# A change to a kernel

A Trainium2 kernel in raw Bass. Each change is traced through the code before it is run; then its result is given, and at the end why.

## The inputs

From the reference program:

~~~python
kernel_name = 'mk_xattn_seq_d2_seqx_r8_d480f5'
~~~

The reference program's inputs, by name, type and shape:

~~~text
x: float32 [8, 256, 128]
ctx_1024: float32 [8, 256, 128]
fside_1x16xSxS2_0: float32 [1, 16, 256, 256]
mask_BxSxS2_bk1: bool [8, 256, 256]
mask_BxSxS2_bk0: bool [8, 256, 256]
L0_xattn_attn_2d_bias: float32 [1, 16, 256, 256]
L0_xattn_sa_wq: float32 [128, 128]
L0_xattn_sa_bq: float32 [128]
L0_xattn_sa_wk: float32 [128, 128]
L0_xattn_sa_bk: float32 [128]
L0_xattn_sa_wv: float32 [128, 128]
L0_xattn_sa_bv: float32 [128]
L0_xattn_sa_wo: float32 [128, 128]
L0_xattn_sa_bo: float32 [128]
L0_xattn_sa_g: float32 [128]
L0_xattn_sa_b: float32 [128]
L0_xattn_ca_wq: float32 [128, 128]
L0_xattn_ca_bq: float32 [128]
L0_xattn_ca_wk: float32 [128, 128]
L0_xattn_ca_bk: float32 [128]
L0_xattn_ca_wv: float32 [128, 128]
L0_xattn_ca_bv: float32 [128]
L0_xattn_ca_wo: float32 [128, 128]
L0_xattn_ca_bo: float32 [128]
L0_xattn_ca_g: float32 [128]
L0_xattn_ca_b: float32 [128]
L0_xattn_ff_w1: float32 [128, 512]
L0_xattn_ff_b1: float32 [512]
L0_xattn_ff_w2: float32 [512, 128]
L0_xattn_ff_b2: float32 [128]
L0_xattn_ff_g: float32 [128]
L0_xattn_ff_b: float32 [128]
L1_xattn_qn_w: float32 [128]
L1_xattn_qn_b: float32 [128]
L1_xattn_cn_w: float32 [128]
L1_xattn_cn_b: float32 [128]
L1_xattn_n2_w: float32 [128]
L1_xattn_n2_b: float32 [128]
L1_xattn_q_w: float32 [128, 128]
L1_xattn_kv_w: float32 [128, 256]
L1_xattn_proj_w: float32 [128, 128]
L1_xattn_proj_b: float32 [128]
L1_xattn_fc1_w: float32 [128, 512]
L1_xattn_fc1_b: float32 [512]
L1_xattn_fc2_w: float32 [512, 128]
L1_xattn_fc2_b: float32 [128]
~~~

## The kernel

This version passes the check below. Parts that the changes do not touch are left out, as marked.

~~~python
import concourse.bass as bass
from concourse import mybir
from contextlib import ExitStack
B, S, D, H, F = 8, 256, 128, 16, 512
P = 128
HD = D // H
NT = S // P
HG = 4
NG = H // HG
PARTS = 4
EPS = 1e-5
MASKED = -2.0 ** 100
SCALE = {"A": float(D) ** -0.5, "C": float(D) ** -0.5, "L": float(HD) ** -0.5}
WEIGHTS = ["Aq", "Ak", "Av", "Cq", "Ck", "Cv", "Ao", "Co", "Lq", "Lk", "Lv", "Lo"]
W_FF = {"w1": 12 * D, "w2": 12 * D + F, "fc1": 12 * D + 2 * F, "fc2": 12 * D + 3 * F}
W_COLS = 12 * D + 4 * F
COLUMN = {"Aq": 0, "Ak": 1, "Cq": 2, "Ck": 3, "b1": 4, "fc1_b": 8}
N_COLUMN = 12
VECTORS = ["Av_b", "Cv_b", "Ao_b", "Co_b", "Lo_b", "ln_A_g", "ln_A_b", "ln_C_g", "ln_C_b", "ln_F_g", "ln_F_b",
           "ln_Q_g", "ln_Q_b", "ln_K_g", "ln_K_b", "ln_N_g", "ln_N_b", "ff_b2", "fc2_b"]
LEAD_S, LEAD_M, LEAD_E = 3, 2, 1
S_BANKS, T_BANKS = 3, 2
COPY_ON_DVE = (1, 3)
STEPS = {
    "first": {2: [("v", "C", 1, 0), ("qk", "C", 1, 0)], 4: [("sel", "C", 1, 0), ("sel", "C", 1, 1)],
              6: [("sel", "C", 1, 2), ("sel", "C", 1, 3)], 7: [("fin", "A", 1, 0)], 11: [("fin", "A", 1, 1)],
              12: [("ready", "C", 1, 0)], 15: [("fin", "A", 1, 2)]},
    "C": {3: [("fin", "A", 0, 3)], 4: [("oT", "A", 0, 0)], 5: [("oproj", "A", 0, 0)],
          6: [("v", "A", 1, 0), ("qk", "A", 1, 0)], 7: [("fin", "C", 0, 0)], 8: [("sel", "A", 1, 0), ("sel", "A", 1, 1)],
          9: [("sel", "A", 1, 2), ("sel", "A", 1, 3)], 11: [("fin", "C", 0, 1)],
          12: [("maskA", "A", 1, 0), ("ready", "A", 1, 0)], 15: [("fin", "C", 0, 2)]},
    "L": {3: [("fin", "C", 0, 3)], 4: [("oT", "C", 0, 0), ("resA", "A", 1, 0)], 5: [("oproj", "C", 0, 0)],
          6: [("v", "C", 1, 0), ("qk", "C", 1, 0)], 7: [("fin", "L", -1, 0)], 8: [("sel", "C", 1, 0), ("sel", "C", 1, 1)],
          9: [("ffT", "F", 0, 0)], 10: [("ff1", "F", 0, 0), ("ff1", "F", 0, 1)], 11: [("fin", "L", -1, 1)],
          12: [("sel", "C", 1, 2), ("sel", "C", 1, 3)], 13: [("ff2", "F", 0, 0)],
          15: [("fin", "L", -1, 2), ("ready", "C", 1, 0)]},
    "A": {1: [("lnK", "K", 0, 0)], 3: [("fin", "L", -1, 3)], 4: [("oT", "L", -1, 0), ("lnQ", "Q", 0, 0)],
          5: [("oproj", "L", -1, 0)], 6: [("resL", "L", 0, 0)], 7: [("fin", "A", 1, 0)], 8: [("lT", "L", 0, 0)],
          9: [("v", "L", 0, 0), ("qk", "L", 0, 0)], 11: [("fin", "A", 1, 1), ("sel", "L", 0, 0), ("sel", "L", 0, 1)],
          12: [("sel", "L", 0, 2), ("sel", "L", 0, 3), ("maskL", "L", 0, 0)],
          15: [("fin", "A", 1, 2), ("ready", "L", 0, 0)]},
}
NO_PSUM = ("maskA", "maskL", "resA", "resL", "lnK", "lnQ", "ready")
PREPARE = [("v", 0), ("qk", 0), ("sel", 0), ("sel", 1), ("sel", 2), ("sel", 3)]
def stages(kind, i, h):
    known = isinstance(i, int)
    return [(s, j, i + d, p) for s, j, d, p in STEPS[kind].get(h, []) if not known or 0 <= i + d < B]
def number_stage_banks():
    found, before = {}, [0, 0]
    def segment(uses):
        for n, use in enumerate(uses):
            found[use] = (n % 2, before[n % 2])
            before[n % 2] += 1
    def of(kind, i):
        return [u for h in range(H) for u in stages(kind, i, h) if u[0] not in NO_PSUM]
    segment([(s, "A", 0, p) for s, p in PREPARE] + of("first", -1) + of("C", 0) + of("L", 0) + of("A", 0))
    for i in range(1, B - 1):
        segment(of("C", i) + of("L", i) + of("A", i))
    segment(of("C", B - 1) + of("L", B - 1) + of("A", B - 1) + of("L", B) + of("A", B))
    return found
USES = number_stage_banks()
def two_layers(nc: bass.Bass, t_x, t_xT, t_c, t_cT, t_mask_a, t_mask_l, t_bias_a, t_bias_c, t_weights, t_columns,
               t_vectors, t_select, t_identity, t_out):
    f32, f32r, bf16, u8 = mybir.dt.float32, mybir.dt.float32r, mybir.dt.bfloat16, mybir.dt.uint8
    ALU, ACT = mybir.AluOpType, mybir.ActivationFunctionType
    with ExitStack() as ctx:
        def sb(name, shape, dt=f32):
            return ctx.enter_context(nc.sbuf_tensor(name, shape, dt))
        def bank(name):
            return ctx.enter_context(nc.psum_tensor(name, [P, 512], f32))
        def sem(name):
            return ctx.enter_context(nc.semaphore(name))
        bias = {"A": sb("bias_a", [P, H, NT, S]), "C": sb("bias_c", [P, H, NT, S])}
        q_stack = {j: sb(f"q_stack_{j}", [P, NG, S], f32r) for j in "ACL"}
        k_stack = {j: sb(f"k_stack_{j}", [P, NG, S], f32r) for j in "ACL"}
        values = {j: sb(f"values_{j}", [P, NT, H, 32]) for j in "ACL"}
        neg_scores = sb("neg_scores", [P, 4, NT, S])
        neg_max_a = sb("neg_max_a", [P, NT, H])
        neg_max_cl = sb("neg_max_cl", [P, NT, H])
        probs = sb("probs", [P, 2, NT, S])
        probsT = sb("probsT", [P, 2, HG, NT, S])
        headsT = sb("headsT", [P, 2, S])
        sums = sb("sums", [P, NT, HG])
        inverse = sb("inverse", [P, NT, HG])
        attended = {j: sb(f"attended_{j}", [P, NT, D]) for j in "ACL"}
        attendedT = sb("attendedT", [P, S])
        qk_plain = sb("qk_plain", [P, 2, S])
        qk_high = sb("qk_high", [P, 2, S], f32r)
        qk_low = sb("qk_low", [P, 2, S], f32r)
        weights = sb("weights", [P, W_COLS])
        columns = sb("columns", [P, N_COLUMN])
        vectors = sb("vectors", [P, len(VECTORS), D])
        select = sb("select", [P, PARTS, NG, P], f32r)
        identity = sb("identity", [P, P])
        identity16 = sb("identity16", [P, P], bf16)
        xT, cT = sb("xT", [P, S]), sb("cT", [P, S])
# ... lines 97 to 107 left out
        ffT = sb("ffT", [P, S])
        hiddenT = sb("hiddenT", [P, F // P, S])
        lT = sb("lT", [P, 2, S])
        x2 = sb("x2", [P, B, NT, D])
        def vec(name):
            return vectors[:, VECTORS.index(name), :]
        def vec2(name):
            return vectors[:, VECTORS.index(name):VECTORS.index(name) + 1, :].broadcast_to([P, NT, D])
        def weight(name):
            n = WEIGHTS.index(name)
            return weights[:, n * D:(n + 1) * D]
        score_bank = [bank(f"score_bank{n}") for n in range(S_BANKS)]
        turn_bank = [bank(f"turn_bank{n}") for n in range(T_BANKS)]
        head_bank = bank("head_bank")
# ... lines 122 to 128 left out
        heads_ready = sem("heads_ready")
        heads_copied = sem("heads_copied")
# ... lines 131 to 152 left out
        LN_STEPS = {k: 3 * NT + (2 if k == "F" else 1) for k in "ACFQKN"}
        LN_PARTS = {k: 4 if k in "AN" else 3 for k in "ACFQKN"}
        def wait(eng, semaphore, value):
            if not isinstance(value, int) or value > 0:
                eng.wait_ge(semaphore, value)
        def settle(eng, value):
            if not isinstance(value, int):
                eng.nop(nofuse=True)
        OFFSET = {(s, j, p): d for kind in "CLA" for u in STEPS[kind].values() for s, j, d, p in u}
        def normalised(eng, k, b, plus=0):
            wait(eng, ln_done[k], b * LN_PARTS[k] + (3 + plus))
        def use_of(stage, job, b, part):
            if isinstance(b, int):
                return USES[(stage, job, b, part)]
            b2 = 2 + OFFSET[(stage, job, part)]
            at, first = USES[(stage, job, b2, part)]
            _, second = USES[(stage, job, b2 + 1, part)]
            return at, b * (second - first) + (first - b2 * (second - first))
        def stage_taken(eng, stage, job, b, part):
            at, before = use_of(stage, job, b, part)
            wait(eng, stage_read[at], before + 1)
        def stage_full(eng, stage, job, b, part):
            at, before = use_of(stage, job, b, part)
            wait(eng, stage_filled[at], before + 1)
            return stage_bank[at], stage_read[at]
        def stage_free(eng, stage, job, b, part):
            at, before = use_of(stage, job, b, part)
            wait(eng, stage_read[at], before)
            return stage_bank[at], stage_filled[at]
        PER = 3 * H
        def times(t, per=1, plus=0):
            i, c = t
            return i * (PER * per) + (c * per + plus)
        def copies(t, on_dve):
            i, c = t
            mine = [h for h in range(HG) if (h in COPY_ON_DVE) == on_dve]
            return i * (PER // HG * len(mine)) + (c // HG * len(mine) + sum(h <= c % HG for h in mine))
        def group(t):
            i, c = t
            return i * (PER // HG) + c // HG
        def later(t, n):
            return t[0], t[1] + n
        def run_jobs(eng, warm, step):
            def slot(kind, i, job, b, t0, prev, nxt):
                for h in range(H):
                    step(h, kind, i, job, b, t0, prev, nxt)
            warm("A", 0, (0, 0))
            slot("first", -1, "A", 0, (0, 0), None, ("C", 0, (0, 16)))
            slot("C", 0, "C", 0, (0, 16), ("A", (0, 0)), None)
            slot("L", 0, None, 0, None, ("C", (0, 16)), None)
            warm("A", 1, (0, 32))
            slot("A", 0, "A", 1, (0, 32), None, ("C", 1, (1, 0)))
            with eng.Fori(1, B - 1) as i:
                slot("C", i, "C", i, (i, 0), ("A", (i, -16)), ("L", i - 1, (i, 16)))
                slot("L", i, "L", i - 1, (i, 16), ("C", (i, 0)), ("A", i + 1, (i, 32)))
                slot("A", i, "A", i + 1, (i, 32), ("L", (i, 16)), ("C", i + 1, (i, 48)))
            z = B - 1
            slot("C", z, "C", z, (z, 0), ("A", (z, -16)), ("L", z - 1, (z, 16)))
            slot("L", z, "L", z - 1, (z, 16), ("C", (z, 0)), None)
            slot("A", z, None, 0, None, ("L", (z, 16)), None)
            warm("L", z, (z, 32))
            slot("L", z + 1, "L", z, (z, 32), None, None)
            slot("A", z + 1, None, 0, None, ("L", (z, 32)), None)
        def ahead(h, lead, job, b, t0, nxt):
            if job is None:
                return None
            if h + lead < H:
                return job, b, h + lead, later(t0, h + lead)
            if nxt is None:
                return None
            return nxt[0], nxt[1], h + lead - H, later(nxt[2], h + lead - H)
        block = ctx.enter_context(nc.Block())
        @block.sync
        def _(sp):
            for_w = weights[:, 0:6 * D]
            sp.dma_start(xT[:], t_xT[0]).then_inc(load["xT"], 16)
            sp.dma_start(for_w, t_weights[:, 0:6 * D]).then_inc(constants, 16)
            sp.dma_start(columns[:], t_columns).then_inc(constants, 16)
            sp.dma_start(probsT[:, 0, :, :, :].rearrange("p a b c -> p (a b c)"), t_select).then_inc(constants, 16)
            sp.dma_start(identity[:], t_identity).then_inc(constants, 16)
            sp.dma_start(vectors[:], t_vectors.rearrange("(a n) d -> a n d", a=1)
                         .broadcast_to([P, len(VECTORS), D])).then_inc(constants, 16)
            sp.dma_start(mask_a8[:], t_mask_a[0].rearrange("(t p) k -> p t k", p=P)).then_inc(load["mask_a"], 16)
            sp.dma_start(cT[:], t_cT[0]).then_inc(load["cT"], 16)
            for j, source in (("A", t_bias_a), ("C", t_bias_c)):
                for g in range(NG):
                    for h in range(g * HG, g * HG + HG):
                        sp.dma_start(bias[j][:, h, :, :], source[h].rearrange("(t p) k -> p t k", p=P))\
                            .then_inc(bias_in[j][g], 16)
                if j == "A":
                    sp.dma_start(x_tok[:], t_x[0].rearrange("(t p) d -> p t d", p=P)).then_inc(load["x"], 16)
                    sp.dma_start(weights[:, 6 * D:], t_weights[:, 6 * D:]).then_inc(late_weights, 16)
            def load_batch(i, more):
                if more:
                    wait(sp, split_done["C"], i * 2 + 2)
                    settle(sp, i)
                    sp.dma_start(xT[:], t_xT[i + 1]).then_inc(load["xT"], 16)
                    wait(sp, mask_ready["A"], i + 1)
                    settle(sp, i)
                    sp.dma_start(mask_a8[:], t_mask_a[i + 1].rearrange("(t p) k -> p t k", p=P))\
                        .then_inc(load["mask_a"], 16)
                    wait(sp, res_ready["A"], i + 1)
                    settle(sp, i)
                    sp.dma_start(x_tok[:], t_x[i + 1].rearrange("(t p) d -> p t d", p=P)).then_inc(load["x"], 16)
                    sp.dma_start(cT[:], t_cT[i + 1]).then_inc(load["cT"], 16)
                wait(sp, ln_steps["K"], i * LN_STEPS["K"])
                settle(sp, i)
                sp.dma_start(c_tok[:], t_c[i].rearrange("(t p) d -> p t d", p=P)).then_inc(load["c"], 16)
                wait(sp, mask_ready["L"], i * 1)
                settle(sp, i)
                sp.dma_start(mask_l8[:], t_mask_l[i].rearrange("(t p) k -> p t k", p=P)).then_inc(load["mask_l"], 16)
            load_batch(0, True)
            with sp.Fori(1, B - 1) as i:
                load_batch(i, True)
            load_batch(B - 1, False)
            with sp.Fori(0, B) as b:
                sp.wait_ge(results_ready, b + 1)
                settle(sp, b)
                sp.dma_start(t_out[b].rearrange("(t p) d -> p t d", p=P), x2[:, b, :, :]).then_inc(stored, 16)
            sp.wait_ge(stored, B * 16)
        @block.tensor
        def _(pe):
            def scores(job, b, h, t):
                g, j = h // HG, h % HG
                out = score_bank[t[1] % S_BANKS]
                if h == 0 and job == "A":
                    wait(pe, mask_ready["A"], b + 1)
                wait(pe, maxima_ready, times(t, NT, -NT * (S_BANKS - 1)))
                if job == "A":
                    pe.matmul(out[:], identity16[:], mask_a[:].rearrange("p t k -> p (t k)"), start=True, stop=False,
                              skip_group_check=True)
                for qt in range(NT):
                    last = pe.matmul(out[:, qt * S:(qt + 1) * S],
                                     q_stack[job][32 * j:32 * j + 32, g, qt * P:(qt + 1) * P],
                                     k_stack[job][32 * j:32 * j + 32, g, :], start=job != "A", stop=True,
                                     skip_group_check=True)
                last.then_inc(scores_ready, 1)
            def turn(h, t):
                out = turn_bank[h % T_BANKS]
                before = later(t, -T_BANKS)
                wait(pe, copied_dve if before[1] % HG in COPY_ON_DVE else copied_act,
                     copies(before, before[1] % HG in COPY_ON_DVE))
                wait(pe, exps_ready, times(t, NT, NT))
                for qt in range(NT):
                    for kt in range(NT):
                        last = pe.transpose(out[:, kt * S + qt * P:kt * S + (qt + 1) * P],
                                            probs[:, h % 2, qt, kt * P:(kt + 1) * P], identity[:])
                last.then_inc(turned, 1)
            def weigh_values(job, g, t):
                n = g % 2
                for on_dve in (False, True):
                    wait(pe, copied_dve if on_dve else copied_act, copies(t, on_dve))
                wait(pe, heads_copied, group(t))
                for kt in range(NT):
                    for j in range(HG):
                        last = pe.matmul(head_bank[32 * j:32 * j + 32, n * S:(n + 1) * S],
                                         values[job][:, kt, g * HG + j, :], probsT[:, n, j, kt, :],
                                         start=kt == 0, stop=kt == NT - 1, skip_group_check=True)
                last.then_inc(heads_ready, 1)
            def dense(use, t_fin):
                stage, job, b, part = use
                if stage == "ready":
                    stage_taken(pe, "v", job, b, 0)
                    for n in range(4):
                        stage_taken(pe, "sel", job, b, n)
                if stage in NO_PSUM:
                    return
                if stage == "fin":
                    wait(pe, heads_copied, group(t_fin) + 1)
                elif stage == "oT":
                    if isinstance(b, int) and b == 0:
                        pe.wait_ge(late_weights, 16)
                    stage_taken(pe, "fin", job, b, 3)
                elif stage == "oproj":
                    stage_taken(pe, "oT", job, b, 0)
                elif stage == "qk" and job == "L":
                    stage_taken(pe, "lT", job, b, 0)
                elif stage == "v" and job != "L":
                    source = "xT" if job == "A" else "cT"
                    wait(pe, load[source], b * 16 + 16)
                elif stage == "sel":
                    wait(pe, split_done[job], b * 2 + 2)
                elif stage == "v" and job == "L":
                    stage_taken(pe, "lT", job, b, 0)
                elif stage == "lT":
                    normalised(pe, "K", b)
                    normalised(pe, "Q", b)
                elif stage == "ffT":
                    normalised(pe, "C", b)
                elif stage == "ff1":
                    stage_taken(pe, "ffT", job, b, 0)
                elif stage == "ff2":
                    stage_taken(pe, "ff1", job, b, 0)
                    stage_taken(pe, "ff1", job, b, 1)
                out, filled = stage_free(pe, *use)
                if stage == "fin":
                    for qt in range(NT):
                        last = pe.transpose(out[:, qt * P:(qt + 1) * P], headsT[:, part % 2, qt * P:(qt + 1) * P],
                                            identity[:])
                elif stage == "oT":
                    for qt in range(NT):
                        last = pe.transpose(out[:, qt * P:(qt + 1) * P], attended[job][:, qt, :], identity[:])
                elif stage == "oproj":
                    for qt in range(NT):
                        last = pe.matmul(out[:, qt * D:(qt + 1) * D], attendedT[:, qt * P:(qt + 1) * P],
                                         weight(job + "o"), start=True, stop=True)
                elif stage == "qk":
                    q_in = lT[:, 0, :] if job == "L" else xT[:]
                    k_in = {"A": xT[:], "C": cT[:], "L": lT[:, 1, :]}[job]
                    pe.matmul(out[:, 0:S], weight(job + "q"), q_in, start=True, stop=True)
# ... lines 363 to 386 left out
                elif stage == "ff2":
                    last = from_hidden(out, "w2")
                last.then_inc(filled, 1)
            def hidden(out, w, part):
                for n in range(2):
                    at = W_FF[w] + (2 * part + n) * P
                    last = pe.matmul(out[:, n * S:(n + 1) * S], weights[:, at:at + P], ffT[:], start=True, stop=True)
                return last
            def from_hidden(out, w):
                for qt in range(NT):
                    for c in range(F // P):
                        at = W_FF[w] + c * D
                        last = pe.matmul(out[:, qt * D:(qt + 1) * D], hiddenT[:, c, qt * P:(qt + 1) * P],
                                         weights[:, at:at + D], start=c == 0, stop=c == F // P - 1)
                return last
            def warm(job, b, t0):
                for h in range(LEAD_S):
                    scores(job, b, h, later(t0, h))
            def step(h, kind, i, job, b, t0, prev, nxt):
                far = ahead(h, LEAD_S, job, b, t0, nxt)
                if far:
                    scores(*far)
                if job:
                    turn(h, later(t0, h))
                if h == 1 and prev:
                    weigh_values(prev[0], NG - 1, later(prev[1], H - 1))
                elif h % HG == 1 and h > 1 and job:
                    g = h // HG - 1
                    weigh_values(job, g, later(t0, g * HG + HG - 1))
                for use in stages(kind, i, h):
                    t_fin = later(prev[1], H - 1) if use[0] == "fin" and h == 3 and prev else \
                        later(t0, (h // HG - 1) * HG) if job and h > 3 else None
                    if use[0] == "fin" and t_fin is None:
                        continue
                    dense(use, t_fin)
            pe.wait_ge(constants, 5 * 16)
            pe.wait_ge(const_steps, 4)
            pe.wait_ge(pads_ready, 6)
            for stage, part in PREPARE + [("ready", 0)]:
                dense((stage, "A", 0, part), None)
            run_jobs(pe, warm, step)
            def turn_rows(b):
                normalised(pe, "N", b)
                wait(pe, rows_copied, b)
                for qt in range(NT):
                    last = pe.transpose(score_bank[0][:, qt * P:(qt + 1) * P], normed["A"][:, qt, :], identity[:])
                last.then_inc(rows_turned, 1)
            def feed_forward(b, more):
                wait(pe, rows_copied, b + 1)
                for n in range(2):
                    wait(pe, gelus_ready, b * 2 + (n - 1))
                    hidden(stage_bank[n], "fc1", n).then_inc(hidden_ready, 1)
                if more:
                    turn_rows(b + 1)
                wait(pe, gelus_ready, b * 2 + 2)
                wait(pe, results_ready, b)
                from_hidden(score_bank[1], "fc2").then_inc(out_ready, 1)
# ... lines 444 to 449 left out
        def _(dve):
# ... lines 451 to 465 left out
            def copy_turned(h, t):
                n = (h // HG) % 2
                wait(dve, turned, times(t, 1, 1))
                wait(dve, heads_ready, group(t) - 1)
                dve.tensor_copy(probsT[:, n, h % HG, :, :].rearrange("p a b -> p (a b)"), turn_bank[h % T_BANKS][:])\
                    .then_inc(copied_dve, 1)
            def layer_norm(k, b, source, first=0):
                done, n = ln_steps[k], b * LN_STEPS[k] + first
                for qt in range(NT):
                    dve.bn_stats(out=stats[k][:, qt, :], in_=source(qt)).then_inc(done, 1)
                for qt in range(NT):
                    dve.wait_ge(done, n + 1 + qt)
                    settle(dve, b)
                    dve.bn_aggr(out=mean_var[k][:, qt, :], in_=stats[k][:, qt, :]).then_inc(done, 1)
                dve.wait_ge(done, n + 2 * NT)
                dve.tensor_scalar(mean_var[k][:, :, 1], mean_var[k][:, :, 1], EPS, None, ALU.add).then_inc(done, 1)
                to = normed["A"] if k == "N" else normed[k]
                for qt in range(NT):
                    dve.scalar_tensor_tensor(out=to[:, qt, :], in0=source(qt), scalar=mean_var[k][:, qt, 0:1],
                                             in1=vec(f"ln_{k}_g"), op0=ALU.subtract, op1=ALU.mult).then_inc(done, 1)
            def dense(use, t_fin):
                stage, job, b, part = use
                if stage == "fin":
                    source, read = stage_full(dve, *use)
                    rows = source[:, 0:NT * P].rearrange("p (t j c) -> p t j c", t=NT, j=HG)
                    steps = group(t_fin) * 2
                    if job == "A":
                        dve.scalar_tensor_tensor(out=sums[:], in0=neg_max_a[:, :, part * HG:(part + 1) * HG],
                                                 scalar=-MASKED / 2, in1=rows[:, :, :, HD], op0=ALU.is_lt,
                                                 op1=ALU.mult).then_inc(fin_steps, 1)
                    else:
                        dve.tensor_copy(sums[:], rows[:, :, :, HD]).then_inc(fin_steps, 1)
                    dve.wait_ge(fin_steps, steps + 1)
                    dve.reciprocal(inverse[:], sums[:]).then_inc(fin_steps, 1)
                    dve.wait_ge(fin_steps, steps + 2)
                    to = attended[job][:, :, part * HG * HD:(part + 1) * HG * HD].rearrange("p t (j c) -> p t j c", j=HG)
                    dve.tensor_tensor(to, rows[:, :, :, 0:HD], inverse[:].unsqueeze(3).broadcast_to([P, NT, HG, HD]),
                                      op=ALU.mult).then_inc(read, 1)
                elif stage == "oproj":
                    source, read = stage_full(dve, *use)
                    rows = source[:, 0:NT * D].rearrange("p (t d) -> p t d", t=NT)
                    if job == "L":
                        wait(dve, res_ready["L"], b + 1)
                        dve.tensor_tensor(x2[:, b, :, :], rows, residual["L"][:], op=ALU.add).then_inc(read, 1)
                    else:
                        if job == "A":
                            wait(dve, res_ready["A"], b + 1)
                        else:
                            normalised(dve, "A", b, 1)
                        dve.tensor_tensor(summed[:], rows, residual[job][:], op=ALU.add).then_inc(read, 1)
                        stage_taken(dve, *use)
                        layer_norm(job, b, lambda qt: summed[:, qt, :])
                elif stage == "qk":
                    stage_taken(dve, *use)
                    dve.tensor_copy(qk_high[:], qk_plain[:]).then_inc(split_done[job], 1)
                    dve.wait_ge(split_done[job], b * 2 + 1)
                    dve.tensor_tensor(qk_low[:], qk_plain[:], qk_high[:].bitcast(f32), op=ALU.subtract)\
                        .then_inc(split_done[job], 1)
                elif stage == "sel" and part % 2 == 1:
                    source, read = stage_full(dve, *use)
                    to = (q_stack if part // 2 == 0 else k_stack)[job]
                    dve.tensor_copy(to[:, 2:4, :].rearrange("p g s -> p (g s)"), source[:]).then_inc(read, 1)
                elif stage == "v" and job != "L":
                    source, read = stage_full(dve, *use)
# ... lines 530 to 533 left out
                elif stage == "ff2":
                    source, read = stage_full(dve, *use)
                    rows = source[:, 0:NT * D].rearrange("p (t d) -> p t d", t=NT)
                    dve.tensor_tensor(ff_out[:], rows, vec2("ff_b2"), op=ALU.add).then_inc(read, 1)
                    stage_taken(dve, *use)
                    normalised(dve, "C", b)
                    dve.scalar_tensor_tensor(out=summed[:], in0=ff_out[:], scalar=0.0, in1=normed["C"][:],
                                             op0=ALU.max, op1=ALU.add).then_inc(ln_steps["F"], 1)
# ... lines 542 to 547 left out
                elif stage == "lnK":
                    dve.wait_ge(load["c"], b * 16 + 16)
                    layer_norm("K", b, lambda qt: c_tok[:, qt, :])
            def warm(job, b, t0):
                for h in range(LEAD_M):
                    maximum(job, b, h, later(t0, h))
            def step(h, kind, i, job, b, t0, prev, nxt):
                far = ahead(h, LEAD_M, job, b, t0, nxt)
                if far:
                    maximum(*far)
                if job and h % HG in COPY_ON_DVE:
                    copy_turned(h, later(t0, h))
                for use in stages(kind, i, h):
                    t_fin = later(prev[1], H - 1) if use[0] == "fin" and h == 3 and prev else \
                        later(t0, (h // HG - 1) * HG) if job and h > 3 else None
                    if use[0] == "fin" and t_fin is None:
                        continue
                    dense(use, t_fin)
            dve.wait_ge(constants, 5 * 16)
            dve.tensor_copy(select[:].rearrange("p a g c -> p (a g c)"),
                            probsT[:, 0, :, :, :].rearrange("p a b c -> p (a b c)")).then_inc(const_steps, 1)
            dve.tensor_copy(identity16[:], identity[:]).then_inc(const_steps, 1)
            for job in "AC":
                at = COLUMN[job + "q"]
                dve.tensor_scalar(columns[:, at:at + 1], columns[:, at:at + 1], SCALE[job], None, ALU.mult)\
                    .then_inc(const_steps, 1)
            for stage, part in PREPARE:
                dense((stage, "A", 0, part), None)
            run_jobs(dve, warm, step)
            def norm_rows(b):
                wait(dve, rows_copied, b)
                layer_norm("N", b, lambda qt: x2[:, b, qt, :])
            def add_result(b):
                normalised(dve, "N", b, 1)
                wait(dve, out_ready, b + 1)
                dve.tensor_tensor(x2[:, b, :, :], score_bank[1][:, 0:NT * D].rearrange("p (t d) -> p t d", t=NT),
                                  residual["A"][:], op=ALU.add).then_inc(results_ready, 1)
# ... lines 585 to 593 left out
        def _(act):
            def exponentials(h, t, job):
                least = neg_max_a if job == "A" else neg_max_cl
                wait(act, turned, times(t, 1, -1))
                for qt in range(NT):
                    wait(act, maxima_ready, times(t, NT, qt + 1))
                    act.activation(probs[:, h % 2, qt, :], neg_scores[:, h % 4, qt, :], ACT.Exp,
                                   bias=least[:, qt, h:h + 1], scale=-1.0).then_inc(exps_ready, 1)
            def copy_turned(h, t):
                n = (h // HG) % 2
                wait(act, turned, times(t, 1, 1))
                wait(act, heads_ready, group(t) - 1)
                act.activation(probsT[:, n, h % HG, :, :].rearrange("p a b -> p (a b)"), turn_bank[h % T_BANKS][:],
                               ACT.Copy).then_inc(copied_act, 1)
            def copy_heads(t, g):
                n = g % 2
                wait(act, heads_ready, group(t) + 1)
                act.activation(headsT[:, n, :], head_bank[:, n * S:(n + 1) * S], ACT.Copy).then_inc(heads_copied, 1)
            def dense(use):
                stage, job, b, part = use
                if stage == "qk":
                    source, read = stage_full(act, *use)
                    if job == "L":
                        act.activation(qk_plain[:, 0, :], source[:, 0:S], ACT.Copy, scale=SCALE[job])
                        act.activation(qk_plain[:, 1, :], source[:, S:2 * S], ACT.Copy).then_inc(read, 1)
                    else:
                        at = COLUMN[job + "q"]
                        act.activation(qk_plain[:, 0, :], source[:, 0:S], ACT.Identity, bias=columns[:, at:at + 1],
                                       scale=SCALE[job])
                        act.activation(qk_plain[:, 1, :], source[:, S:2 * S], ACT.Identity,
                                       bias=columns[:, at + 1:at + 2]).then_inc(read, 1)
                elif stage == "sel" and part % 2 == 0:
                    source, read = stage_full(act, *use)
                    to = (q_stack if part // 2 == 0 else k_stack)[job]
                    act.activation(to[:, 0:2, :].rearrange("p g s -> p (g s)"), source[:], ACT.Copy).then_inc(read, 1)
                elif stage == "v" and job == "L":
                    source, read = stage_full(act, *use)
                    act.activation(values[job][:, :, :, 0:HD],
                                   source[:, 0:NT * D].rearrange("p (t h c) -> p t h c", t=NT, h=H), ACT.Copy)\
                        .then_inc(read, 1)
                elif stage in ("oT", "ffT"):
                    source, read = stage_full(act, *use)
                    act.activation((attendedT if stage == "oT" else ffT)[:], source[:, 0:S], ACT.Copy).then_inc(read, 1)
                elif stage == "lT":
                    source, read = stage_full(act, *use)
                    act.activation(lT[:].rearrange("p a s -> p (a s)"), source[:], ACT.Copy).then_inc(read, 1)
                elif stage == "ff1":
                    source, read = stage_full(act, *use)
                    hidden(source, part, ACT.Relu, "b1").then_inc(read, 1)
            def hidden(source, part, func, bias_name):
                for n in range(2):
                    c = 2 * part + n
                    at = COLUMN[bias_name] + c
                    last = act.activation(hiddenT[:, c, :], source[:, n * S:(n + 1) * S], func,
                                          bias=columns[:, at:at + 1])
                return last
            def warm(job, b, t0):
                exponentials(0, t0, job)
            def step(h, kind, i, job, b, t0, prev, nxt):
                far = ahead(h, LEAD_E, job, b, t0, nxt)
                if far:
                    exponentials(far[2], far[3], far[0])
                if job and h % HG not in COPY_ON_DVE:
                    copy_turned(h, later(t0, h))
                if h == 2 and prev:
                    copy_heads(later(prev[1], H - 1), NG - 1)
                elif h % HG == 2 and h > 2 and job:
                    copy_heads(later(t0, (h // HG - 1) * HG), h // HG - 1)
                for use in stages(kind, i, h):
                    dense(use)
# ... lines 664 to 668 left out
            def copy_rows(b):
                wait(act, rows_turned, b + 1)
                act.activation(ffT[:], score_bank[0][:, 0:S], ACT.Copy).then_inc(rows_copied, 1)
            def gelus(b):
                for n in range(2):
                    wait(act, hidden_ready, b * 2 + (n + 1))
                    hidden(stage_bank[n], n, ACT.Gelu, "fc1_b").then_inc(gelus_ready, 1)
# ... lines 676 to 681 left out
        def _(pool):
            def normalise(k, b):
                to = normed["A"] if k == "N" else normed[k]
                n = b * LN_PARTS[k]
                wait(pool, ln_steps[k], b * LN_STEPS[k] + (LN_STEPS[k] - NT))
                pool.tensor_tensor(rstd[k][:], mean_var[k][:, :, 1], minus_half[:], op=ALU.pow).then_inc(ln_done[k], 1)
                wait(pool, ln_done[k], n + 1)
                wait(pool, ln_steps[k], b * LN_STEPS[k] + LN_STEPS[k])
                pool.tensor_tensor(to[:], to[:], rstd[k][:].unsqueeze(2).broadcast_to([P, NT, D]), op=ALU.mult)\
                    .then_inc(ln_done[k], 1)
                wait(pool, ln_done[k], n + 2)
                pool.tensor_tensor(to[:], to[:], vec2(f"ln_{k}_b"), op=ALU.add).then_inc(ln_done[k], 1)
            def dense(use, t_before):
                stage, job, b, part = use
                if stage == "maskA":
                    wait(pool, load["mask_a"], b * 16 + 16)
                    if t_before:
                        wait(pool, scores_ready, times(t_before))
                    settle(pool, b)
                    pool.tensor_scalar(mask_a[:], mask_a8[:], MASKED, None, ALU.mult).then_inc(mask_ready["A"], 1)
                elif stage == "maskL":
                    wait(pool, load["mask_l"], b * 16 + 16)
                    if t_before:
                        wait(pool, maxima_ready, times(t_before, NT))
                    settle(pool, b)
                    pool.tensor_scalar(mask_l[:], mask_l8[:], MASKED, None, ALU.mult).then_inc(mask_ready["L"], 1)
                elif stage == "resA":
                    wait(pool, load["x"], b * 16 + 16)
                    wait(pool, ln_steps["A"], b * LN_STEPS["A"] - 3 * NT)
                    pool.tensor_tensor(residual["A"][:], x_tok[:], vec2("Ao_b"), op=ALU.add).then_inc(res_ready["A"], 1)
                elif stage == "oproj" and job in "AC":
                    normalise(job, b)
                    if job == "A":
                        normalised(pool, "A", b)
                        pool.tensor_tensor(residual["C"][:], normed["A"][:], vec2("Co_b"), op=ALU.add)\
                            .then_inc(ln_done["A"], 1)
                elif stage == "ff2":
                    normalise("F", b)
                elif stage in ("lnQ", "lnK"):
                    normalise(job, b)
                elif stage == "resL":
                    if not isinstance(b, int) or b > 0:
                        stage_taken(pool, "oproj", "L", b - 1, 0)
                    normalised(pool, "F", b)
                    pool.tensor_tensor(residual["L"][:], normed["F"][:], vec2("Lo_b"), op=ALU.add)\
                        .then_inc(res_ready["L"], 1)
            def step(h, kind, i, job, b, t0, prev, nxt):
                for use in stages(kind, i, h):
                    dense(use, later(prev[1], H) if prev else None)
            pool.memset(minus_half[:], -0.5).then_inc(halves_ready, 1)
            pool.wait_ge(halves_ready, 1)
            for n, job in enumerate("ACL"):
                pool.memset(values[job][:], 0.0).then_inc(pads_ready, 1)
                pool.wait_ge(pads_ready, 2 * n + 1)
                pool.memset(values[job][:, :, :, HD:HD + 1], 1.0).then_inc(pads_ready, 1)
            dense(("maskA", "A", 0, 0), None)
            pool.wait_ge(constants, 5 * 16)
            dense(("resA", "A", 0, 0), None)
            run_jobs(pool, lambda *_: None, step)
            def rows(b):
                normalise("N", b)
                wait(pool, results_ready, b)
                pool.tensor_tensor(residual["A"][:], x2[:, b, :, :], vec2("fc2_b"), op=ALU.add)\
                    .then_inc(ln_done["N"], 1)
# ... lines 746 to 748 left out
def selections():
    import numpy as np
    m = np.zeros((P, PARTS, NG, P), np.float32)
    for g in range(NG):
        for j in range(HG):
            for part in range(PARTS):
                for d in range(HD):
                    row, col = (g * HG + j) * HD + d, 32 * j + HD * part + d
                    m[row, part // 2, g, col] = 1.0
                    m[row, 2 + part % 2, g, col] = 1.0
    return m.reshape(P, PARTS * NG * P)
def kernel(**inputs):
# ... lines 761 to 768 left out
    def by_rows(w):
        return w.reshape(F // P, P, D).transpose(1, 0, 2).reshape(P, F)
# ... lines 771 to 789 left out
    for name in arrays:
        arrays[name] = np.ascontiguousarray(arrays[name])
        args.append(nc.dram_tensor("in_" + name, arrays[name].shape, mybir.dt.from_np(arrays[name].dtype),
                                   kind="ExternalInput").ap())
    args.append(nc.dram_tensor("out", (B, S, D), mybir.dt.float32, kind="ExternalOutput").ap())
# ... lines 795 to 798 left out
~~~

## The check

Each version is built for the chip and then run in the instruction-level simulator with its race detector on. The run must end, and the outputs must be finite and agree with the reference within bounds. A version can fail by a data race, a semaphore race, a deadlock, NaN or inf, wrong values, a read of memory that it has not written, or a refusal by the build. The simulator fills memory that was never written with NaN and refuses most reads of bytes that still belong to an earlier tile.

## Change 1, to the kernel above

~~~diff
--- before.py
+++ after.py
@@ -22,26 +22,22 @@
 S_BANKS, T_BANKS = 3, 2
 COPY_ON_DVE = (1, 3)
 STEPS = {
-    "first": {2: [("v", "C", 1, 0), ("qk", "C", 1, 0)], 4: [("sel", "C", 1, 0), ("sel", "C", 1, 1)],
-              6: [("sel", "C", 1, 2), ("sel", "C", 1, 3)], 7: [("fin", "A", 1, 0)], 11: [("fin", "A", 1, 1)],
-              12: [("ready", "C", 1, 0)], 15: [("fin", "A", 1, 2)]},
-    "C": {3: [("fin", "A", 0, 3)], 4: [("oT", "A", 0, 0)], 5: [("oproj", "A", 0, 0)],
-          6: [("v", "A", 1, 0), ("qk", "A", 1, 0)], 7: [("fin", "C", 0, 0)], 8: [("sel", "A", 1, 0), ("sel", "A", 1, 1)],
-          9: [("sel", "A", 1, 2), ("sel", "A", 1, 3)], 11: [("fin", "C", 0, 1)],
-          12: [("maskA", "A", 1, 0), ("ready", "A", 1, 0)], 15: [("fin", "C", 0, 2)]},
-    "L": {3: [("fin", "C", 0, 3)], 4: [("oT", "C", 0, 0), ("resA", "A", 1, 0)], 5: [("oproj", "C", 0, 0)],
-          6: [("v", "C", 1, 0), ("qk", "C", 1, 0)], 7: [("fin", "L", -1, 0)], 8: [("sel", "C", 1, 0), ("sel", "C", 1, 1)],
-          9: [("ffT", "F", 0, 0)], 10: [("ff1", "F", 0, 0), ("ff1", "F", 0, 1)], 11: [("fin", "L", -1, 1)],
-          12: [("sel", "C", 1, 2), ("sel", "C", 1, 3)], 13: [("ff2", "F", 0, 0)],
-          15: [("fin", "L", -1, 2), ("ready", "C", 1, 0)]},
-    "A": {1: [("lnK", "K", 0, 0)], 3: [("fin", "L", -1, 3)], 4: [("oT", "L", -1, 0), ("lnQ", "Q", 0, 0)],
-          5: [("oproj", "L", -1, 0)], 6: [("resL", "L", 0, 0)], 7: [("fin", "A", 1, 0)], 8: [("lT", "L", 0, 0)],
-          9: [("v", "L", 0, 0), ("qk", "L", 0, 0)], 11: [("fin", "A", 1, 1), ("sel", "L", 0, 0), ("sel", "L", 0, 1)],
-          12: [("sel", "L", 0, 2), ("sel", "L", 0, 3), ("maskL", "L", 0, 0)],
-          15: [("fin", "A", 1, 2), ("ready", "L", 0, 0)]},
+    "first": {2: [("qk", "C", 1, 0)], 3: [("split", "C", 1, 0)], 4: [("v", "C", 1, 0)], 6: [("sel", "C", 1, 0)],
+              7: [("sel", "C", 1, 1)], 8: [("sel", "C", 1, 2)], 9: [("sel", "C", 1, 3)], 12: [("fin", "A", 1, 0)]},
+    "C": {0: [("qk", "A", 1, 0)], 1: [("split", "A", 1, 0)], 2: [("v", "A", 1, 0)], 4: [("fin", "A", 0, 1)],
+          5: [("sel", "A", 1, 0)], 6: [("oT", "A", 0, 0)], 7: [("sel", "A", 1, 1)], 8: [("oproj", "A", 0, 0)],
+          9: [("sel", "A", 1, 2)], 10: [("sel", "A", 1, 3)], 12: [("fin", "C", 0, 0), ("maskA", "A", 1, 0)]},
+    "L": {0: [("qk", "C", 1, 0)], 1: [("split", "C", 1, 0)], 2: [("v", "C", 1, 0)], 4: [("fin", "C", 0, 1)],
+          5: [("sel", "C", 1, 0)], 6: [("oT", "C", 0, 0), ("resA", "A", 1, 0)], 7: [("sel", "C", 1, 1)],
+          8: [("oproj", "C", 0, 0)], 9: [("sel", "C", 1, 2)], 10: [("sel", "C", 1, 3)], 11: [("ffT", "F", 0, 0)],
+          12: [("fin", "L", -1, 0)], 13: [("ff1", "F", 0, 0)], 14: [("ff1", "F", 0, 1)]},
+    "A": {0: [("ff2", "F", 0, 0)], 1: [("lnK", "K", 0, 0)], 3: [("lnQ", "Q", 0, 0)], 4: [("fin", "L", -1, 1)],
+          6: [("oT", "L", -1, 0)], 7: [("lT", "L", 0, 0)], 8: [("oproj", "L", -1, 0)], 9: [("qk", "L", 0, 0)],
+          10: [("split", "L", 0, 0), ("v", "L", 0, 0), ("resL", "L", 0, 0)], 12: [("fin", "A", 1, 0), ("maskL", "L", 0, 0)],
+          11: [("sel", "L", 0, 0)], 13: [("sel", "L", 0, 1)], 14: [("sel", "L", 0, 2)], 15: [("sel", "L", 0, 3)]},
 }
-NO_PSUM = ("maskA", "maskL", "resA", "resL", "lnK", "lnQ", "ready")
-PREPARE = [("v", 0), ("qk", 0), ("sel", 0), ("sel", 1), ("sel", 2), ("sel", 3)]
+NO_PSUM = ("maskA", "maskL", "resA", "resL", "lnK", "lnQ", "split")
+PREPARE = [("qk", 0), ("split", 0), ("v", 0), ("sel", 0), ("sel", 1), ("sel", 2), ("sel", 3)]
 def stages(kind, i, h):
     known = isinstance(i, int)
     return [(s, j, i + d, p) for s, j, d, p in STEPS[kind].get(h, []) if not known or 0 <= i + d < B]
@@ -53,7 +49,7 @@
             before[n % 2] += 1
     def of(kind, i):
         return [u for h in range(H) for u in stages(kind, i, h) if u[0] not in NO_PSUM]
-    segment([(s, "A", 0, p) for s, p in PREPARE] + of("first", -1) + of("C", 0) + of("L", 0) + of("A", 0))
+    segment([(s, "A", 0, p) for s, p in PREPARE if s not in NO_PSUM] + of("first", -1) + of("C", 0) + of("L", 0) + of("A", 0))
     for i in range(1, B - 1):
         segment(of("C", i) + of("L", i) + of("A", i))
     segment(of("C", B - 1) + of("L", B - 1) + of("A", B - 1) + of("L", B) + of("A", B))
@@ -79,9 +75,9 @@
         neg_max_cl = sb("neg_max_cl", [P, NT, H])
         probs = sb("probs", [P, 2, NT, S])
         probsT = sb("probsT", [P, 2, HG, NT, S])
-        headsT = sb("headsT", [P, 2, S])
-        sums = sb("sums", [P, NT, HG])
-        inverse = sb("inverse", [P, NT, HG])
+        headsT = sb("headsT", [P, NG, S])
+        sums = sb("sums", [P, NT, H // 2])
+        inverse = sb("inverse", [P, NT, H // 2])
         attended = {j: sb(f"attended_{j}", [P, NT, D]) for j in "ACL"}
         attendedT = sb("attendedT", [P, S])
         qk_plain = sb("qk_plain", [P, 2, S])
@@ -190,6 +186,9 @@
         def group(t):
             i, c = t
             return i * (PER // HG) + c // HG
+        def fins_before(t):
+            i, c = t
+            return i * (PER // (H // 2)) + c // (H // 2)
         def later(t, n):
             return t[0], t[1] + n
         def run_jobs(eng, warm, step):
@@ -221,6 +220,10 @@
             if nxt is None:
                 return None
             return nxt[0], nxt[1], h + lead - H, later(nxt[2], h + lead - H)
+        def last_head(use, t0, prev):
+            if use[0] != "fin":
+                return None
+            return later(t0, H // 2 - 1) if use[3] == 0 else later(prev[1], H - 1)
         block = ctx.enter_context(nc.Block())
         @block.sync
         def _(sp):
@@ -275,6 +278,10 @@
             def scores(job, b, h, t):
                 g, j = h // HG, h % HG
                 out = score_bank[t[1] % S_BANKS]
+                if h == 0 and isinstance(b, int):
+                    stage_taken(pe, "v", job, b, 0)
+                    for n in range(4):
+                        stage_taken(pe, "sel", job, b, n)
                 if h == 0 and job == "A":
                     wait(pe, mask_ready["A"], b + 1)
                 wait(pe, maxima_ready, times(t, NT, -NT * (S_BANKS - 1)))
@@ -311,10 +318,6 @@
                 last.then_inc(heads_ready, 1)
             def dense(use, t_fin):
                 stage, job, b, part = use
-                if stage == "ready":
-                    stage_taken(pe, "v", job, b, 0)
-                    for n in range(4):
-                        stage_taken(pe, "sel", job, b, n)
                 if stage in NO_PSUM:
                     return
                 if stage == "fin":
@@ -322,12 +325,12 @@
                 elif stage == "oT":
                     if isinstance(b, int) and b == 0:
                         pe.wait_ge(late_weights, 16)
-                    stage_taken(pe, "fin", job, b, 3)
+                    stage_taken(pe, "fin", job, b, 1)
                 elif stage == "oproj":
                     stage_taken(pe, "oT", job, b, 0)
                 elif stage == "qk" and job == "L":
                     stage_taken(pe, "lT", job, b, 0)
-                elif stage == "v" and job != "L":
+                elif stage == "qk":
                     source = "xT" if job == "A" else "cT"
                     wait(pe, load[source], b * 16 + 16)
                 elif stage == "sel":
@@ -347,8 +350,10 @@
                 out, filled = stage_free(pe, *use)
                 if stage == "fin":
                     for qt in range(NT):
-                        last = pe.transpose(out[:, qt * P:(qt + 1) * P], headsT[:, part % 2, qt * P:(qt + 1) * P],
-                                            identity[:])
+                        for n in range(2):
+                            at = (2 * qt + n) * P
+                            last = pe.transpose(out[:, at:at + P], headsT[:, 2 * part + n, qt * P:(qt + 1) * P],
+                                                identity[:])
                 elif stage == "oT":
                     for qt in range(NT):
                         last = pe.transpose(out[:, qt * P:(qt + 1) * P], attended[job][:, qt, :], identity[:])
@@ -406,6 +411,8 @@
                 far = ahead(h, LEAD_S, job, b, t0, nxt)
                 if far:
                     scores(*far)
+                for use in stages(kind, i, h):
+                    dense(use, last_head(use, t0, prev))
                 if job:
                     turn(h, later(t0, h))
                 if h == 1 and prev:
@@ -413,16 +420,10 @@
                 elif h % HG == 1 and h > 1 and job:
                     g = h // HG - 1
                     weigh_values(job, g, later(t0, g * HG + HG - 1))
-                for use in stages(kind, i, h):
-                    t_fin = later(prev[1], H - 1) if use[0] == "fin" and h == 3 and prev else \
-                        later(t0, (h // HG - 1) * HG) if job and h > 3 else None
-                    if use[0] == "fin" and t_fin is None:
-                        continue
-                    dense(use, t_fin)
             pe.wait_ge(constants, 5 * 16)
             pe.wait_ge(const_steps, 4)
             pe.wait_ge(pads_ready, 6)
-            for stage, part in PREPARE + [("ready", 0)]:
+            for stage, part in PREPARE:
                 dense((stage, "A", 0, part), None)
             run_jobs(pe, warm, step)
             def turn_rows(b):
@@ -487,10 +488,10 @@
                 stage, job, b, part = use
                 if stage == "fin":
                     source, read = stage_full(dve, *use)
-                    rows = source[:, 0:NT * P].rearrange("p (t j c) -> p t j c", t=NT, j=HG)
-                    steps = group(t_fin) * 2
+                    rows = source[:].rearrange("p (t j c) -> p t j c", t=NT, j=H // 2)
+                    steps = fins_before(t_fin) * 2
                     if job == "A":
-                        dve.scalar_tensor_tensor(out=sums[:], in0=neg_max_a[:, :, part * HG:(part + 1) * HG],
+                        dve.scalar_tensor_tensor(out=sums[:], in0=neg_max_a[:, :, part * H // 2:(part + 1) * H // 2],
                                                  scalar=-MASKED / 2, in1=rows[:, :, :, HD], op0=ALU.is_lt,
                                                  op1=ALU.mult).then_inc(fin_steps, 1)
                     else:
@@ -498,8 +499,9 @@
                     dve.wait_ge(fin_steps, steps + 1)
                     dve.reciprocal(inverse[:], sums[:]).then_inc(fin_steps, 1)
                     dve.wait_ge(fin_steps, steps + 2)
-                    to = attended[job][:, :, part * HG * HD:(part + 1) * HG * HD].rearrange("p t (j c) -> p t j c", j=HG)
-                    dve.tensor_tensor(to, rows[:, :, :, 0:HD], inverse[:].unsqueeze(3).broadcast_to([P, NT, HG, HD]),
+                    to = attended[job][:, :, part * D // 2:(part + 1) * D // 2]\
+                        .rearrange("p t (j c) -> p t j c", j=H // 2)
+                    dve.tensor_tensor(to, rows[:, :, :, 0:HD], inverse[:].unsqueeze(3).broadcast_to([P, NT, H // 2, HD]),
                                       op=ALU.mult).then_inc(read, 1)
                 elif stage == "oproj":
                     source, read = stage_full(dve, *use)
@@ -515,8 +517,8 @@
                         dve.tensor_tensor(summed[:], rows, residual[job][:], op=ALU.add).then_inc(read, 1)
                         stage_taken(dve, *use)
                         layer_norm(job, b, lambda qt: summed[:, qt, :])
-                elif stage == "qk":
-                    stage_taken(dve, *use)
+                elif stage == "split":
+                    stage_taken(dve, "qk", job, b, 0)
                     dve.tensor_copy(qk_high[:], qk_plain[:]).then_inc(split_done[job], 1)
                     dve.wait_ge(split_done[job], b * 2 + 1)
                     dve.tensor_tensor(qk_low[:], qk_plain[:], qk_high[:].bitcast(f32), op=ALU.subtract)\
@@ -558,11 +560,7 @@
                 if job and h % HG in COPY_ON_DVE:
                     copy_turned(h, later(t0, h))
                 for use in stages(kind, i, h):
-                    t_fin = later(prev[1], H - 1) if use[0] == "fin" and h == 3 and prev else \
-                        later(t0, (h // HG - 1) * HG) if job and h > 3 else None
-                    if use[0] == "fin" and t_fin is None:
-                        continue
-                    dense(use, t_fin)
+                    dense(use, last_head(use, t0, prev))
             dve.wait_ge(constants, 5 * 16)
             dve.tensor_copy(select[:].rearrange("p a g c -> p (a g c)"),
                             probsT[:, 0, :, :, :].rearrange("p a b c -> p (a b c)")).then_inc(const_steps, 1)
@@ -608,7 +606,7 @@
             def copy_heads(t, g):
                 n = g % 2
                 wait(act, heads_ready, group(t) + 1)
-                act.activation(headsT[:, n, :], head_bank[:, n * S:(n + 1) * S], ACT.Copy).then_inc(heads_copied, 1)
+                act.activation(headsT[:, g, :], head_bank[:, n * S:(n + 1) * S], ACT.Copy).then_inc(heads_copied, 1)
             def dense(use):
                 stage, job, b, part = use
                 if stage == "qk":
~~~

### Trace

1. Hunks in order.
- STEPS: `fin` goes from four parts to two. The new stage `split` is separated from `qk`. `v` now comes after `qk`. `sel`, `ff2`, `oT`, `oproj` and `lT` move, and `ready` is gone. NO_PSUM and PREPARE follow.
- `number_stage_banks` filters PREPARE by NO_PSUM.
- `headsT` becomes [P, NG, S]; `sums` and `inverse` become [P, NT, 8].
- `fins_before` and `last_head` are new.
- `scores` takes the old ready waits, only for an integer `b`.
- PE dense: `oT` waits on fin part 1. The load wait moves from `v` to `qk`. fin makes four transposes.
- PE step: dense runs before `turn` and `weigh_values`.
- DVE: fin is reshaped, `split` replaces `qk`, and the step uses `last_head`.
- ACT: `copy_heads` writes `headsT[:, g, :]`.

2. fin shapes. The columns start at `(2 * qt + n) * P`, that is 0, 128, 256 and 384, filling one 512-column fp32 bank. `rows` is t=2, j=8, c=32, product 512. `part * H // 2` is 0 or 8, and `part * D // 2` is 0 or 64, which matches 8 heads of HD=8. The new inverse shape [P,2,8] broadcast to [P,2,8,8] fits `rows[:, :, :, 0:HD]`. One PSUM input per Vector instruction remains. This closes.

3. fin counts. `fins_before` is `i*6 + c//8`. Job A at (0,0): c=7 gives 0, c=15 gives 1. Job C at (0,16): c=23 gives 2, c=31 gives 3. In the loop, prev A is (i,-16), and later 15 gives (i,-1), which is 6i-1, the fin just before C's part 0 at 6i+2-... For C at (i,0), c=7 gives 6i, so the sequence is consecutive. Two `fin_steps` increments per fin agree with `* 2`.

4. `last_head` with None: could `prev[1]` or `t0` fail? In L at i=0 the L fin has b=-1 and is filtered; C's part 1 has prev ("C",(0,16)). In A at z+1 the L part 1 has prev ("L",(z,32)). In L at z+1 part 0 uses t0=(z,32). The others are filtered by `0 <= i + d < B`. This closes.

5. headsT reuse. Group 0 is copied at h=6, group 1 at h=10, and fin part 0 is at h=12 with `heads_copied` ≥ group+1. Group 2 is copied at h=14, group 3 at the next h=2, and fin part 1 is at h=4. Is slot 0 overwritten at the next h=6 before fin part 0 read it? The copy waits on `heads_ready` from `weigh_values` at h=5, which PE issues after that fin, and the Trainium skill's TensorE page states that matmuls complete in program order. This closes.

6. Bank numbering. One loop trip has C 10, L 13 and A 12 uses, 35 in all: 18 on bank 0, 17 on bank 1. The trips i=1..6 filter nothing, so the linear form in `use_of` holds. Segments restart at bank 0 after a last use on bank 0, which `stage_free` covers by its count.

7. Dropped `ready` waits. Inside Fori, `b` is not an int, so `scores` waits for no `sel`. Is q_stack/k_stack written by then? sel A ends at C h=10 and scores A begin at L h=13, with uses of both banks between. sel C ends at L h=10, scores at A h=13, likewise. sel L part 3 is at A h=15 (index 34, bank 0) and part 2 is index 33 (bank 1). The next C trip's `qk` (index 0, bank 0) and `v` (index 1, bank 1) call `stage_free`, whose `wait(eng, stage_read[at], before)` includes them, well before h=13. `v` is covered the same way. Closed by `stage_free`.

8. Deadlock from dense before turn. ff2 at A h=0 waits on ff1 part 1, read by ACT at L h=14. ACT there needs `turned` for head 14, which PE issued at L h=14. sel L at A h=11 needs DVE's split at h=10, which needs ACT's qk read at h=9; nothing there needs turn 11. lT at A h=7 needs K and Q, normalised by Pool after h=1 and h=3 (lnQ's DVE lines are left out). No cycle is visible.

9. Overwrites of values and stacks. v C at L h=2 follows `weigh_values` for C group 3 at L h=1 on PE, and the copy into values waits on `stage_filled`. sel writes follow the last scores of the old batch, h=12 of the job's own slot. This closes.

10. Now the input buffers, because `v` and `qk` have exchanged places. The sync engine's gate is unchanged: `wait(sp, split_done["C"], i * 2 + 2)`, then the xT load, then `wait(sp, mask_ready["A"], i + 1)`, then `wait(sp, res_ready["A"], i + 1)`, then the x_tok load and `sp.dma_start(cT[:], t_cT[i + 1])`. Before the change, v C was issued before qk C, so the split implied that both had finished reading. xT first: its readers for batch i are qk A, v A and qk C, and v A of batch i runs one slot before qk C of batch i. split C is later than all three. xT closes.

11. cT: its readers for batch i are qk C (`"C": cT[:]`) and v C. The v matmul body is left out, but the old line chose `source = "xT" if job == "A" else "cT"` for v, so v C reads cT. Take i=0. In "first", qk C is at h=2, split C at h=3 and v C at h=4. split needs only `stage_taken(dve, "qk", job, b, 0)`. After it, `split_done["C"]` is 2 and the first gate opens.

12. Do the other two gates order v C? `mask_ready["A"]` ≥ 1 comes from Pool's prologue `dense(("maskA", "A", 0, 0), None)`, and `res_ready["A"]` ≥ 1 from `dense(("resA", "A", 0, 0), None)`. Neither depends on v C. So `cT[1]` may be issued while PE has not run v C of batch 0 at h=4.

13. Is there an indirect order? DVE's h=3 does `copy_turned(3)`, waiting on `turned`, which PE raises at h=3; v C comes in the next PE step. PE order places v C after that event, never before it. PE's v has no load wait left, and the sync engine waits on no `stage_read` or `stage_filled`. Nothing orders that matmul's read of cT against the DMA write.

14. Middle trip, i=3: split C of batch 3 is at L (i=2) h=1, v C at h=2. `res_ready["A"]` ≥ 4 comes from resA of batch 3 at Pool's L h=6, but Pool is not in step with PE. It waits only on load x and `ln_steps["A"]` ≥ 3*7-6 = 15, the first stats of A's norm of batch 2, from the C slot at h=8. `mask_ready["A"]` is from C h=12. All can precede v C. The same hole exists on each trip.

15. Weighing. fin, banks, counts and the removed ready waits hold. The cT reload is unordered with v C from the first batch on; a detector that goes by order would report it there, while one that only sees overlapping times may miss it, since PE is usually soon past h=4. If the write did land early, wrong values would follow. The forecast is a data race on cT.

Verdict before the run: it fails with a data race (chance of passing: 22 in 100).

### Result

The version failed with a data race.

~~~text
RaceCondition: Single-core race (core 0)
WRITE(cT) without proper synchronization with prior op READ(cT) which is PE instruction #63, but this WRITE is only synchronized with PE instructions through #59. The current op is SDMA packets on HWDGE queue of SP (qSPDynamicHW) engines 0,1,2,3,4,5,6,7,8,9,10,11,12,13,14,15 (#45 on engine 0).
Prior Instruction I-269 :  PE Matmult wait:S[stage_read1]>=3 out=[dt.float32@stage_bank1_set:[[512, 128], [1, 128]]] in=[dt.float32@weights_set+640:[[3584, 128], [1, 128]], dt.float32@cT_set:[[256, 128], [1, 128]]] start_tensor_calc=True stop_tensor_calc=True tile_size=(128, 128) tile_position=(0, 0) 
Current Instruction I-100 :  SP DMACopy out=[dt.float32@cT_set:[[256, 128], [1, 256]]] in=[dt.float32@in_ctx_turned_set+32768:[[256, 128], [1, 256]]] queue=qSPDynamicHW mode=Copy oob_is_err=True cce_op=AluOpType.bypass single_packet=False ant_dge_precooked=True  update:S[load_cT]+=16
~~~

## Trying a fix

Steps 11 to 13 found it. I-269, PE #63, is the `v` C matmul of batch 0 (`weights` offset 640 is `Cv`); I-100 reloads `cT`, ordered only through PE #59. The reload needs a gate behind `v` C, such as that batch's first C score.

~~~diff
--- before.py
+++ after.py
@@ -258,4 +258,7 @@
                     settle(sp, i)
                     sp.dma_start(x_tok[:], t_x[i + 1].rearrange("(t p) d -> p t d", p=P)).then_inc(load["x"], 16)
+                    t_scores = (0, H) if isinstance(i, int) and i == 0 else (i, 0)
+                    wait(sp, scores_ready, times(t_scores, 1, 1))
+                    settle(sp, i)
                     sp.dma_start(cT[:], t_cT[i + 1]).then_inc(load["cT"], 16)
                 wait(sp, ln_steps["K"], i * LN_STEPS["K"])
~~~

The C scores of batch i begin at (0, 16) for batch 0 and (i, 0) after it, so the wait asks for 17 or 48 * i + 1. PE issues that score after `v` C. It comes at head 13 of "first" or "A", before `c_tok` and the new `cT` are needed, so no deadlock is expected. The main risk is a second fault in the rescheduled stages, hidden so far or resting on left-out lines. Chance of passing: 82 in 100.

The patched version passed the check.

The run confirms the gate and shows no second fault under this schedule; no run of the patched version on a chip is shown. The wait cures the fault and keeps the new stage order. It orders more than `v` C: the score comes 9 heads later in "first" and 27 heads later for the other batches, from head 2 of "L" to head 13 of "A", and it waits for events of its own, such as `maxima_ready`. The reload can no longer run beside the PE stages between `v` C and that score, and the `c_tok` and `mask_l8` loads queue behind it.

## Why change 1 failed

A reload must be ordered behind every reader of the buffer; the Trainium skill's page "Trainium Architecture — The Big Picture" calls unsynced concurrent access to the same memory a real hazard. In the passing kernel `v` was issued before `qk`, so the split implied that both reads of `cT` were done. After the change the split can be done before `v` C has read `cT`, and nothing else orders the reload behind that read. A run of the changed version on the chip could therefore give wrong values; no such run is shown.

The trace in hindsight. The forecast was right, and steps 10 to 13 decided it. Step 3 is false in "C's part 0 at 6i+2-...": `fins_before((i, 7))` is 6i, as its next sentence needs. Step 6 is false for the first segment in "after a last use on bank 0": it has 6+7+10+12+9 = 44 uses and ends on bank 1; the loop trips of 35 do end on bank 0. The message answers step 15's doubt about the detector: it reports a missing order, at the first batch, and prints no times, so whether the two accesses overlapped is not shown. Step 11 takes `v`'s operand from the old wait, its matmul being left out; the message confirms it. Step 8 rests partly on left-out lines; the patched version shows no deadlock in the simulator.

To carry over. When a stage that reads an input buffer is moved behind the stage whose completion releases that buffer for reloading, check that the reload's gate still follows every reader.
